# A change to a kernel

A Trainium2 kernel in Tile. Each change is traced through the code before it is run; then its result is given, and at the end why.

## The inputs

From the reference program:

~~~python
kernel_name = 'mk_sandwich_d1_jaxref_r4_da72ca'
_drawn_inputs = setup_inputs
def setup_inputs(seed: int=0):
    np.random.seed(seed)
    _w = jnp.asarray
    def _L0_attn_setup():
        import jax, jax.numpy as jnp
        import numpy as np
        DIM = 256
        DIM_HEAD = 64
        HEADS = DIM // DIM_HEAD
        B, N = (2, 512)
        LN_EPS = 1e-05
        RMS_EPS = 1e-08
        def _rmsnorm(x, gamma):
            d = x.shape[-1]
            norm = jnp.linalg.norm(x, axis=-1, keepdims=True) * d ** (-0.5)
            return x / jnp.maximum(norm, RMS_EPS) * gamma
        def _layernorm(x, gamma, beta):
            mu = jnp.mean(x, axis=-1, keepdims=True)
            var = jnp.var(x, axis=-1, keepdims=True)
            return (x - mu) * jax.lax.rsqrt(var + LN_EPS) * gamma + beta
        key = jax.random.key(seed)
        ks = jax.random.split(key, 8)
        s = DIM ** (-0.5)
        return {'x': jax.random.normal(ks[0], (B, N, DIM), dtype=jnp.float32), 'ln_gamma': jnp.ones((DIM,), jnp.float32), 'ln_beta': jnp.zeros((DIM,), jnp.float32), 'q_gamma': jnp.ones((DIM_HEAD,), jnp.float32), 'k_gamma': jnp.ones((DIM_HEAD,), jnp.float32), 'w_q': jax.random.normal(ks[1], (DIM, DIM), jnp.float32) * s, 'w_k': jax.random.normal(ks[2], (DIM, DIM), jnp.float32) * s, 'w_v': jax.random.normal(ks[3], (DIM, DIM), jnp.float32) * s, 'w_o': jax.random.normal(ks[4], (DIM, DIM), jnp.float32) * s, 'b_o': jnp.zeros((DIM,), jnp.float32)}
    _L0_attn_in = _L0_attn_setup()
    def _L0_ffn_setup():
        import jax, jax.numpy as jnp
        import numpy as np
        B, S, H, E = (2, 2048, 256, 8)
        SCALE = 0.5
        key = jax.random.key(seed)
        k1, k2 = jax.random.split(key)
        x = jax.random.normal(k1, (B, S, H), dtype=jnp.float32)
        gate_w = jax.random.normal(k2, (E, H), dtype=jnp.float32) * 0.02
        coeff = SCALE * (1.0 + 0.05 * jnp.arange(E, dtype=jnp.float32))
        expert_w = coeff[:, None, None] * jnp.eye(H, dtype=jnp.float32)
        return {'x': x, 'gate_w': gate_w, 'expert_w': expert_w}
    _L0_ffn_in = _L0_ffn_setup()
    _d = {'L0_attn_x': _L0_attn_in['x'], 'L0_attn_ln_gamma': _L0_attn_in['ln_gamma'], 'L0_attn_ln_beta': _L0_attn_in['ln_beta'], 'L0_attn_q_gamma': _L0_attn_in['q_gamma'], 'L0_attn_k_gamma': _L0_attn_in['k_gamma'], 'L0_attn_w_q': _L0_attn_in['w_q'], 'L0_attn_w_k': _L0_attn_in['w_k'], 'L0_attn_w_v': _L0_attn_in['w_v'], 'L0_attn_w_o': _L0_attn_in['w_o'], 'L0_attn_b_o': _L0_attn_in['b_o'], 'L0_ffn_gate_w': _L0_ffn_in['gate_w'], 'L0_ffn_expert_w': _L0_ffn_in['expert_w']}
    _x0 = _d['L0_attn_x']
    _d['L0_attn_x'] = jax.random.normal(jax.random.fold_in(jax.random.key(seed), 1), (2, 2048, 256), dtype=_x0.dtype)
    del _x0
    return _d
def setup_inputs(seed=0):
    import zlib
    import numpy as np
    out = dict(_drawn_inputs(seed))
    spreads = {'L0_attn_ln_gamma': (1.0, 0.2),
     'L0_attn_ln_beta': (0.0, 0.1),
     'L0_attn_q_gamma': (1.0, 0.2),
     'L0_attn_k_gamma': (1.0, 0.2),
     'L0_attn_b_o': (0.0, 0.1)}
    factors = {}
    for name, (base, spread) in spreads.items():
        noise = np.random.default_rng([zlib.crc32(name.encode()), seed]).standard_normal(out[name].shape)
        drawn = base * np.exp(spread * noise) if base else spread * noise
        out[name] = jnp.asarray(drawn.astype(out[name].dtype))
    for name, factor in factors.items():
        out[name] = (out[name] * factor).astype(out[name].dtype)
    return out
~~~

## The kernel

This version passes the check below. Parts that the changes do not touch are left out, as marked.

~~~python
from contextlib import ExitStack
import concourse.bass as bass
import concourse.tile as tile
from concourse import mybir
from concourse.masks import make_identity, make_upper_triangular
from concourse._compat import with_exitstack
F32 = mybir.dt.float32
I32 = mybir.dt.int32
U32 = mybir.dt.uint32
AF = mybir.ActivationFunctionType
ALU = mybir.AluOpType
AX = mybir.AxisListType
LN_EPS = 1e-5
RMS_EPS = 1e-8
GAMMA_MAX = 5.0
@with_exitstack
def kernel_body(
    ctx: ExitStack,
    tc: tile.TileContext,
    x: bass.AP,
    ln_gamma: bass.AP,
    ln_beta: bass.AP,
# ... lines 23 to 32 left out
):
    nc = tc.nc
    P = 128
    B, N, D = x.shape
    E = gate_w.shape[0]
    DH = q_gamma.shape[0]
    H = D // DH
    NCH = D // P
    NT = N // P
    NTT = B * NT
    KB = 512
    NKB = N // KB
    QT4 = KB // P
    XG = 4
    HP = P // DH
    const = ctx.enter_context(tc.tile_pool(name="const", bufs=1))
    store = ctx.enter_context(tc.tile_pool(name="store", bufs=1))
# ... lines 50 to 52 left out
    def load_x(g, pool, tag="xg", bufs=2):
        if pool:
            xs[g] = pool.tile([P, XG, D], F32, tag=tag, name=f"x{g}", bufs=bufs)
        else:
            xs[g] = xs[g - 2]
        nc.sync.dma_start(
            out=xs[g],
            in_=x_f[g * XG * P : (g + 1) * XG * P, :].rearrange("(c p) d -> p c d", p=P),
        )
    def x_tile(t):
        return xs[t // XG][:, t % XG, :]
    gq_all = const.tile([P, DH], F32, tag="gq_all", name="gq_all")
    gk_all = const.tile([P, DH], F32, tag="gk_all", name="gk_all")
    nc.sync.dma_start(out=gq_all, in_=q_gamma.partition_broadcast(P))
    nc.sync.dma_start(out=gk_all, in_=k_gamma.partition_broadcast(P))
    load_x(0, store, "xg0", 1)
    def load_raw(raw, src, name):
        w = raw.tile([P, NCH, D], F32, tag="wraw", name=name)
        nc.scalar.dma_start(out=w, in_=src.rearrange("(c p) i -> p c i", p=P))
        return w
    ident = const.tile([P, P], F32, tag="ident", name="ident")
    make_identity(nc, ident)
    eps = const.tile([P, 1], F32, tag="eps", name="eps")
    nc.gpsimd.memset(eps, LN_EPS)
    mhalf = const.tile([P, 2 * H], F32, tag="mhalf", name="mhalf")
    nc.gpsimd.memset(mhalf, -0.5)
    ones = const.tile([P, 1], F32, tag="ones", name="ones")
    nc.gpsimd.memset(ones, 1.0)
    eidx = const.tile([P, E], F32, tag="eidx", name="eidx")
    for e in range(E):
        nc.gpsimd.memset(eidx[:, e : e + 1], float(e - E))
    g_ln = const.tile([P, NCH], F32, tag="g_ln", name="g_ln")
    b_ln = const.tile([P, NCH], F32, tag="b_ln", name="b_ln")
    nc.gpsimd.dma_start(out=g_ln, in_=ln_gamma.rearrange("(c p) -> p c", p=P))
    nc.gpsimd.dma_start(out=b_ln, in_=ln_beta.rearrange("(c p) -> p c", p=P))
    g_q = const.tile([P, 1], F32, tag="g_q", name="g_q")
    g_k = const.tile([P, 1], F32, tag="g_k", name="g_k")
    for r in range(HP):
        nc.gpsimd.dma_start(out=g_q[r * DH : (r + 1) * DH, :], in_=q_gamma.unsqueeze(1))
        nc.gpsimd.dma_start(out=g_k[r * DH : (r + 1) * DH, :], in_=k_gamma.unsqueeze(1))
    g_q8 = const.tile([P, 1], F32, tag="g_q8", name="g_q8")
    nc.gpsimd.tensor_scalar(g_q8, g_q, DH**-0.5, None, ALU.mult)
    bo = const.tile([P, D], F32, tag="bo", name="bo")
    nc.gpsimd.dma_start(out=bo, in_=b_o.partition_broadcast(P))
    gate_raw = const.tile([E, D], F32, tag="gate_raw", name="gate_raw")
    nc.gpsimd.dma_start(out=gate_raw, in_=gate_w)
    gqk = const.tile([P, DH], F32, tag="gqk", name="gqk")
    nc.vector.tensor_tensor(gqk, gq_all, gk_all, ALU.mult)
    gqk2 = const.tile([P, DH], F32, tag="gqk2", name="gqk2")
    nc.vector.tensor_tensor(gqk2, gqk, gqk, ALU.mult)
    gmx2 = const.tile([P, 1], F32, tag="gmx2", name="gmx2")
    nc.vector.tensor_reduce(gmx2, gqk2, AX.X, ALU.max)
    bounded = const.tile([P, 1], I32, tag="bounded", name="bounded")
    nc.vector.tensor_scalar(bounded, gmx2, GAMMA_MAX**2, None, ALU.is_le)
    bound = const.tile([P, 1], F32, tag="bound", name="bound")
    nc.scalar.activation(bound, gmx2, AF.Sqrt, scale=float(DH))
    nbound = const.tile([P, 1], F32, tag="nbound", name="nbound")
    nc.vector.tensor_scalar(nbound, bound, -1.0, None, ALU.mult)
    wqkT = const.tile([P, NCH, 2, D], F32, tag="wqkT", name="wqkT")
    wvT = const.tile([P, NCH, D], F32, tag="wvT", name="wvT")
    woT = const.tile([P, NCH, D], F32, tag="woT", name="woT")
    gateT = const.tile([P, NCH, E], F32, tag="gateT", name="gateT")
    with ExitStack() as s:
        raw = s.enter_context(tc.tile_pool(name="raw_w", bufs=3))
        psum_w = s.enter_context(tc.tile_pool(name="psum_w", bufs=4, space=bass.MemoryType.PSUM))
        def turn_weight(w, dst, name):
            pt = psum_w.tile([P, KB // P, P], F32, tag="ps_w", name=name)
            for ic in range(NCH):
                for oc in range(NCH):
                    nc.tensor.transpose(
                        pt[:, ic * NCH + oc, :], w[:, oc, ic * P : (ic + 1) * P], ident
                    )
            nc.vector.tensor_copy(dst, pt.rearrange("p (i o) c -> p i (o c)", i=NCH))
        wq_raw = load_raw(raw, w_q, "wq_raw")
        wk_raw = load_raw(raw, w_k, "wk_raw")
        turn_weight(wq_raw, wqkT[:, :, 0, :], "pt_wq")
        wv_raw = load_raw(raw, w_v, "wv_raw")
        turn_weight(wk_raw, wqkT[:, :, 1, :], "pt_wk")
        turn_weight(wv_raw, wvT, "pt_wv")
        load_x(1, store, "xg1", 1)
        wo_raw = load_raw(raw, w_o, "wo_raw")
        turn_weight(wo_raw, woT, "pt_wo")
        pt = psum_w.tile([P, KB // P, P], F32, tag="ps_w", name="pt_gate")
        for ic in range(NCH):
            nc.tensor.transpose(
                pt[:, ic, :E], gate_raw[:, ic * P : (ic + 1) * P], ident[:E, :E]
            )
        nc.vector.tensor_copy(gateT, pt[:, :NCH, :E])
    def choose(small, pg, t, pick=None):
        top = small.tile([P, 1], F32, tag="top", name=f"top{t}")
        nc.vector.tensor_reduce(top, pg, AX.X, ALU.max)
        tied = small.tile([P, E], F32, tag="tied", name=f"tied{t}")
        nc.vector.scalar_tensor_tensor(tied, pg, top, eidx, ALU.is_equal, ALU.mult)
        first = small.tile([P, 1], F32, tag="first", name=f"first{t}")
        nc.vector.tensor_reduce(first, tied, AX.X, ALU.min)
        if pick is None:
            pick = small.tile([P, E], F32, tag="pick", name=f"pick{t}")
        nc.vector.tensor_scalar(pick, eidx, first, None, ALU.is_equal)
        return pick
    def turn_expert(w, pt, dst):
        for ic in range(NCH):
            for oc in range(NCH):
                nc.tensor.transpose(
                    pt[:, ic * NCH + oc, :], w[:, oc, ic * P : (ic + 1) * P], ident
                )
        nc.vector.tensor_copy(dst, pt.rearrange("p (i o) c -> p i (o c)", i=NCH))
    def bounded_path():
        psum = path.enter_context(
            tc.tile_pool(name="psum_b", bufs=1, space=bass.MemoryType.PSUM)
        )
        raw = path.enter_context(tc.tile_pool(name="raw_b", bufs=2))
        small = path.enter_context(tc.tile_pool(name="small_b", bufs=8))
        kv = path.enter_context(tc.tile_pool(name="kv", bufs=2))
        path.enter_context(
            tc.manual_schedule(
                engines={
# ... lines 169 to 175 left out
        wk = path.enter_context(tc.tile_pool(name="wk", bufs=2))
        route = path.enter_context(tc.tile_pool(name="route", bufs=1))
        dram = path.enter_context(
            tc.tile_pool(name="dram", bufs=1, space=bass.MemoryType.DRAM)
        )
        weTd = dram.tile([E, P, NCH, D], F32, tag="weTd", name="weTd")
        before = route.tile([P, P], F32, tag="before", name="before")
        make_upper_triangular(nc, before, 1.0, diag=False)
        allones = route.tile([P, P], F32, tag="allones", name="allones")
        nc.gpsimd.memset(allones, 1.0)
        def ramp(n, step, per_partition, name):
            r = route.tile([P, n], F32, tag=name, name=name)
            nc.gpsimd.iota(
                r,
                [[step, n]],
                base=0,
                channel_multiplier=per_partition,
                allow_small_or_imprecise_dtypes=True,
            )
            return r
        col = ramp(P, 1, 0, "col")
        col128 = ramp(NT + E, P, 0, "col128")
        token = ramp(NT, P, 1, "token")
        def ps_m(name):
            return psum.tile([P, KB], F32, tag="ps_m", name=name, bufs=3)
        def ps_s(name):
            return psum.tile([P, HP, KB], F32, tag="ps_s", name=name, bufs=2)
        def rsqrt(dst, src, scale, shift, op):
            n = src.shape[-1]
            t = small.tile([P, 2 * H], F32, tag="rs_t", name="rs_t")
            nc.vector.tensor_scalar(t[:, :n], src, scale, shift, ALU.mult, op)
            nc.gpsimd.tensor_tensor(dst, t[:, :n], mhalf[:, :n], ALU.pow)
        def moments(src, name):
            st = small.tile([P, nc.vector.BN_STATS_DIM], F32, tag="st", name=f"st_{name}")
            nc.vector.bn_stats(st, src)
            mv = small.tile([P, nc.vector.BN_AGGR_DIM], F32, tag="mv", name=f"mv_{name}")
            nc.vector.bn_aggr(mv, st)
            rs = small.tile([P, 1], F32, tag="rs", name=f"rs_{name}")
            return mv, rs
        def norm(src, name, shift=None):
            mv, rs = moments(src, name)
            if shift is None:
                shift = small.tile([P, 1], F32, tag="shift", name=f"shift_{name}")
            if attending:
                rsqrt(rs, mv[:, 1:2], 1.0, LN_EPS, ALU.add)
                nc.gpsimd.tensor_scalar(shift, mv[:, 0:1], rs, -1.0, ALU.mult, ALU.mult)
            else:
                sd = small.tile([P, 1], F32, tag="sd", name=f"sd_{name}")
                nc.scalar.activation(sd, mv[:, 1:2], AF.Sqrt, bias=eps)
                nc.vector.reciprocal(rs, sd)
                nc.vector.tensor_scalar(shift, mv[:, 0:1], rs, -1.0, ALU.mult, ALU.mult)
            return rs, shift
        class Batch:
            def __init__(self, b):
                self.b = b
                self.QT = [None] * NKB
                self.done = set()
                self.KT = kv.tile([P, NCH, N], F32, tag="KT", name=f"KT{b}")
                self.V = kv.tile([P, NT, D], F32, tag="V", name=f"V{b}")
        def project(bt, t):
# ... lines 236 to 240 left out
            xn = wk.tile([P, D], F32, tag="xn", name=f"xn_{n}")
# ... lines 242 to 248 left out
            xnT = wk.tile([P, NCH, P], F32, tag="xnT", name=f"xnT_{n}")
# ... lines 250 to 276 left out
            qk = wk.tile([P, 2 * D], F32, tag="qk", name=f"qk_{n}", bufs=4)
            nc.scalar.copy(qk, pqk)
            nc.scalar.copy(bt.V[:, t, :], pv[:, :D])
            sq = wk.tile([P, 2 * D], F32, tag="sq", name=f"sq_{n}", bufs=1)
            nc.scalar.activation(sq, qk, AF.Square)
            yield
            ss = small.tile([P, 2 * H], F32, tag="ss", name=f"ss_{n}")
            nc.vector.tensor_reduce(
                ss, sq.rearrange("p (g d) -> p g d", d=DH), AX.X, ALU.add
            )
            rn = small.tile([P, 2 * H], F32, tag="rn", name=f"rn_{n}")
            rsqrt(rn, ss, 1.0 / DH, RMS_EPS * RMS_EPS, ALU.max)
            yield
            qk3 = qk.rearrange("p (g d) -> p g d", d=DH)
            nc.vector.tensor_tensor(
                qk3, qk3, rn.unsqueeze(2).to_broadcast([P, 2 * H, DH]), ALU.mult
            )
            yield
            pt = ps_m(f"pt_qk{n}")
            for c in range(2 * NCH):
                nc.tensor.transpose(
                    pt[:, c * P : (c + 1) * P], qk[:, c * P : (c + 1) * P], ident
                )
            cols = bass.ts(t, P)
            qb, j = divmod(t, QT4)
            if bt.QT[qb] is None:
                bt.QT[qb] = kv.tile([P, NCH, KB], F32, tag="QT", name=f"QT{n}", bufs=NKB + 1)
# ... lines 304 to 308 left out
            if bt.b == 0:
                nc.vector.tensor_scalar(qt, pt3[:, :NCH, :], g_q8, None, ALU.mult)
            else:
                nc.scalar.activation(qt, pt3[:, :NCH, :], AF.Copy, scale=g_q8)
            bt.done.add(t)
            yield
        def expert_weights(e):
            w = load_raw(raw, expert_w[e], f"we_raw{e}")
            yield
            yield
            wt = raw.tile([P, NCH, D], F32, tag="wraw", name=f"weT{e}")
            turn_expert(w, ps_m(f"pt_we{e}").rearrange("p (a c) -> p a c", c=P), wt)
            nc.sync.dma_start(out=weTd[e], in_=wt)
            yield
        weD = None
        ring = None
        ring_free = [True] * (NT // NCH)
        def load_experts():
            nonlocal weD, ring
            ring = kv.tile([P, NT, D], F32, tag="V", name="ring")
            weD = kv.tile([P, NCH, E, D], F32, tag="KT", name="weD")
            for e in range(E):
                nc.sync.dma_start(out=weD[:, :, e, :], in_=weTd[e])
            yield
        class Group:
            def __init__(self, name, n):
                self.name, self.T, self.S, self.met = name, n, n + E - 1, 0
                self.picks = route.tile([P, n, E], F32, tag=f"picks{name}", name=f"picks{name}")
                self.pos = route.tile([P, n], U32, tag=f"pos{name}", name=f"pos{name}")
                self.src = route.tile([P, self.S], U32, tag=f"src{name}", name=f"src{name}")
                self.exp = route.tile([P, self.S], I32, tag=f"exp{name}", name=f"exp{name}")
                self.away = route.tile([P, n], F32, tag=f"away{name}", name=f"away{name}")
                rows = dict(x2=n * P, x2n=n * P, fn=self.S * P)
                for k, v in rows.items():
                    setattr(self, k, dram.tile([v, D], F32, tag=k + name, name=k + name))
        def order(gr):
            T, S, n = gr.T, gr.S, gr.name
            ps = ps_m(f"rank{n}")
            picks = gr.picks.rearrange("p t e -> p (t e)")
            nc.tensor.matmul(ps[:, : T * E], before, picks, start=True, stop=True)
            nc.tensor.matmul(ps[:, P : P + T * E], allones, picks, start=True, stop=True)
            rank = ps[:, : T * E].rearrange("p (t e) -> p t e", e=E)
            count = ps[:, P : P + T * E].rearrange("p (t e) -> p t e", e=E)
            def te(name):
                return wk.tile([P, NT, E], F32, tag="te", name=f"{name}{n}", bufs=3)[:, :T, :]
# ... lines 354 to 364 left out
            over = wk.tile([P, E, NT], F32, tag="over", name=f"over{n}", bufs=1)[:, :, :T]
# ... lines 366 to 371 left out
            tiles = small.tile([P, E], F32, tag="tiles", name=f"tiles{n}")
# ... lines 373 to 375 left out
            while k < E:
                more = small.tile([P, E], F32, tag="tiles", name=f"end{k}_{n}")
# ... lines 378 to 381 left out
            start = small.tile([P, E], F32, tag="start", name=f"start{n}")
# ... lines 383 to 390 left out
            pos = small.tile([P, NT], F32, tag="pos", name=f"posf{n}", bufs=1)[:, :T]
# ... lines 392 to 394 left out
            sl = wk.tile([P, NT + E, E - 1], F32, tag="over", name=f"sl{n}", bufs=1)[:, :S, :]
# ... lines 396 to 401 left out
            exp = small.tile([P, NT + E], F32, tag="exp", name=f"expf{n}", bufs=1)[:, :S]
            nc.vector.tensor_reduce(exp, sl, AX.X, ALU.add)
            nc.vector.tensor_copy(gr.exp, exp)
            ge = wk.tile([P, NT, NT + E], F32, tag="ge", name=f"ge{n}", bufs=1)[:, :T, : S + 1]
# ... lines 406 to 411 left out
            tile_1 = small.tile([P, NT], F32, tag="t1", name=f"t1{n}", bufs=1)[:, :T]
            nc.vector.tensor_reduce(tile_1, ge, AX.X, ALU.add)
            row = small.tile([P, NT], F32, tag="row", name=f"row{n}", bufs=1)[:, :T]
            nc.vector.tensor_scalar(row, tile_1, -float(P), float(P), ALU.mult, ALU.add)
            nc.vector.tensor_tensor(row, row, pos, ALU.add)
            ids = wk.tile([P, NT, NT + E], F32, tag="ids", name=f"ids{n}", bufs=1)[:, :T, :S]
# ... lines 418 to 422 left out
            for t in range(0, T, QT4):
                eq = wk.tile([P, 2 * D], F32, tag="qk", name=f"inrow{n}_{t}", bufs=4)
# ... lines 425 to 452 left out
        def places(gr, j):
            n = f"{gr.name}{j}"
            xg = wk.tile([P, D], F32, tag="xgath", name=f"xg{n}", bufs=7)
# ... lines 456 to 484 left out
            xT = wk.tile([P, NCH, P], F32, tag="xT", name=f"xT{n}", bufs=5)
# ... lines 486 to 493 left out
            f = wk.tile([P, D], F32, tag="fl", name=f"f{n}", bufs=5)
# ... lines 495 to 497 left out
            fn = wk.tile([P, D], F32, tag="fn", name=f"fn{n}")
# ... lines 499 to 501 left out
        def collect(gr, t):
            n = f"{gr.name}{t}"
            rows = slice(t * P, (t + 1) * P)
            fn = wk.tile([P, D], F32, tag="fg", name=f"fg{n}")
# ... lines 506 to 513 left out
            x2 = wk.tile([P, D], F32, tag="xr", name=f"x2g{n}")
# ... lines 515 to 517 left out
            o = wk.tile([P, D], F32, tag="o", name=f"og{n}")
# ... lines 519 to 524 left out
        def tokens(bt, qb, j, oTs, rts, gr):
# ... lines 526 to 538 left out
            for c in range(NCH):
                for r in range(HP):
                    z = wk.tile([P, D], F32, tag="y", name=f"y{tt}_{c}_{r}", bufs=3)
# ... lines 542 to 550 left out
            xr = wk.tile([P, D], F32, tag="xr", name=f"xr{tt}")
# ... lines 552 to 554 left out
            else:
                away = small.tile([P, 1], F32, tag="away", name=f"away{tt}")
            scale, _ = norm(y, f"z{tt}", away)
            yield
            x2 = wk.tile([P, D], F32, tag="x2", name=f"x2_{tt}", bufs=4)
# ... lines 560 to 562 left out
            x2n = wk.tile([P, D], F32, tag="x2n", name=f"x2n{tt}", bufs=3)
# ... lines 564 to 574 left out
            xT = wk.tile([P, NCH, P], F32, tag="xT", name=f"xT{tt}", bufs=5)
# ... lines 576 to 595 left out
            EB = KB // D
            for g in range(E // EB):
                pe = ps_m(f"pe{tt}_{g}")
                for c in range(NCH):
                    nc.tensor.matmul(
# ... lines 601 to 606 left out
                for i in range(EB):
                    e = g * EB + i
                    tag = ("f", 2) if e < E - 1 else ("fl", 5)
                    z = wk.tile([P, D], F32, tag=tag[0], name=f"f{tt}_{e}", bufs=tag[1])
                    nc.vector.scalar_tensor_tensor(
# ... lines 612 to 614 left out
                        f,
                        ALU.mult,
                        ALU.add,
                    )
                    f = z
            scale, shift = norm(f, f"f{tt}")
            both = small.tile([P, 1], F32, tag="both", name=f"both{tt}")
            nc.gpsimd.tensor_tensor(both, shift, away, ALU.add)
            yield
            o = wk.tile([P, D], F32, tag="o", name=f"o{tt}")
            nc.vector.scalar_tensor_tensor(o, f, scale, x2, ALU.mult, ALU.add)
            nc.vector.tensor_scalar(o, o, both, None, ALU.add)
            nc.sync.dma_start(out=out_f[tt * P : (tt + 1) * P, :], in_=o)
            yield
        queue, running = [], []
        def early(g):
            firsts.add(g)
            return g
        firsts = set()
        def between(now):
            new = []
            while queue and queue[0][0] <= now:
                new.append(queue.pop(0)[1])
                if new[-1] in firsts:
                    next(new[-1])
            old = running[:]
            running.extend(new)
            for g in old + [g for g in new if g not in firsts]:
                if next(g, running) is running:
                    running.remove(g)
        batches = [Batch(b) for b in range(B)]
        for t in range(NT):
            queue.append((t, project(batches[0], t)))
        steps = [
            (b, qb, c, kc)
# ... lines 650 to 655 left out
        for name, first, n in (("A", 0, NT), ("B", NT, NT - QT4)):
            groups.append(Group(name, n))
            groups[-1].first = first
        queue.append((NT + NT * NKB + 4, load_experts()))
        PAIR = 2
        def fetch(g):
            load_x(g, None)
            yield
        def projected(t):
            return NT + 4 + 3 * t
        for t in range(NT):
            queue.append((projected(t), project(batches[1], t)))
        for g in range(2, NTT // XG):
            last = (g - 1) * XG - 1
            queue.append((last + 1 if last < NT else projected(last - NT) + 1, fetch(g)))
        for e in range(E):
            queue.append((NT + 2 * e, expert_weights(e)))
        queue.sort(key=lambda q: q[0])
        def ready(i):
            b, qb, c, kc = steps[i]
            return batches[b].done.issuperset({kc, *range(qb * QT4, (qb + 1) * QT4)})
        def scores(i):
            b, qb, c, kc = steps[i]
            bt = batches[b]
            s = ps_s(f"s{i}")
            for r in range(HP):
                rows = slice(r * DH, (r + 1) * DH)
                nc.tensor.matmul(
                    s[:, r, :],
                    bt.KT[rows, c, bass.ts(kc, P)],
                    bt.QT[qb][rows, c, :],
                    start=True,
                    stop=True,
                )
            p = wk.tile([P, HP, KB], F32, tag="p", name=f"p{i}", bufs=5)
            nc.scalar.activation(p, s, AF.Exp, bias=nbound)
            return p
        def block_sums(i, acc, rt):
            sm = ps_m(f"sm{i}")
            for r in range(HP):
                for j in range(QT4):
# ... lines 697 to 705 left out
        def add(i, p):
            nonlocal acc, first
            kc = steps[i][3]
            if kc == 0:
                first = p
            elif kc == 1:
                acc = wk.tile([P, HP, KB], F32, tag="acc", name=f"acc{i}", bufs=2)
                nc.vector.tensor_tensor(acc, first, p, ALU.add)
            else:
                nc.vector.tensor_tensor(acc, acc, p, ALU.add)
        def weigh(i, p):
            nonlocal po
            b, qb, c, kc = steps[i]
            if kc == 0:
                po = psum.tile([P, KB], F32, tag="ps_o", name=f"po{i}", bufs=1)
# ... lines 721 to 732 left out
        now = lead = 0
        while not all(ready(i) for i in range(PAIR)):
            between(now)
            now += 1
        held = [scores(i) for i in range(PAIR)]
        for g in range(len(steps) // PAIR):
# ... lines 739 to 745 left out
            for i, p in zip(mine, held):
                add(i, p)
            between(now)
            now += 1
            for i, p in zip(mine, held):
                weigh(i, p)
            held = ahead
            b, qb, c, kc = steps[mine[-1]]
            if kc == NT - 1:
                oT = wk.tile([P, KB], F32, tag="oT", name=f"oT{g}", bufs=4)
                nc.scalar.copy(oT, po)
                rt = small.tile([P, HP * QT4], F32, tag="rt", name=f"rt{g}")
                queue.append((now, block_sums(g, acc, rt)))
                oTs.append(oT)
                rts.append(rt)
                if c == NCH - 1:
                    tt = b * NT + qb * QT4
                    gr = next((g for g in groups if g.first <= tt < g.first + g.T), None)
                    last = gr and tt + QT4 == gr.first + gr.T
                    gap = 2 if last else 4 if then else 1
                    for j in range(QT4):
                        queue.append(
                            (now + 1 + gap * j, tokens(batches[b], qb, j, oTs, rts, gr))
                        )
                    oTs, rts = [], []
                queue.sort(key=lambda q: q[0])
        attending = False
        while queue or running:
            between(now)
            now += 1
    def general_path():
        psum = path.enter_context(
            tc.tile_pool(name="psum_g", bufs=1, space=bass.MemoryType.PSUM)
        )
        raw = path.enter_context(tc.tile_pool(name="raw_g", bufs=2))
        small = path.enter_context(tc.tile_pool(name="small_g", bufs=4))
        gst = path.enter_context(tc.tile_pool(name="gst", bufs=1))
        weT = gst.tile([P, NCH, E, D], F32, tag="weT", name="weT")
        ew_raw = {}
        for g in range(NTT // XG):
            load_x(g, gst, f"g_x{g}", 1)
        def ps_s(name):
            return psum.tile([P, KB], F32, tag="ps_s", name=name, bufs=5)
        def ps_t(name):
            return psum.tile([P, KB // P, P], F32, tag="ps_t", name=name, bufs=2)
        def ps_o(name):
            return psum.tile([P, DH], F32, tag="ps_o", name=name, bufs=1)
        def norm_scalars(src, name):
            st = small.tile([P, nc.vector.BN_STATS_DIM], F32, tag="st", name=f"st_{name}")
            nc.vector.bn_stats(st, src)
            mv = small.tile([P, nc.vector.BN_AGGR_DIM], F32, tag="mv", name=f"mv_{name}")
            nc.vector.bn_aggr(mv, st)
            sd = small.tile([P, 1], F32, tag="sd", name=f"sd_{name}")
            nc.scalar.activation(sd, mv[:, 1:2], AF.Sqrt, bias=eps)
            rs = small.tile([P, 1], F32, tag="rsd", name=f"rsd_{name}")
            nc.vector.reciprocal(rs, sd)
            return mv[:, 0:1], rs
        def layernorm(dst, src, name):
            mean, rs = norm_scalars(src, name)
            nc.vector.tensor_scalar(dst, src, mean, rs, ALU.subtract, ALU.mult)
        ys = [gst.tile([P, D], F32, tag=f"y{t}", name=f"y{t}") for t in range(NTT)]
        with ExitStack() as attn_ctx:
            kv = attn_ctx.enter_context(tc.tile_pool(name="kv", bufs=1))
            wk = attn_ctx.enter_context(tc.tile_pool(name="wk", bufs=2))
            def project(b):
                QT = kv.tile([P, NCH, N], F32, tag="QT", name=f"QT{b}")
                KT = kv.tile([P, NCH, N], F32, tag="KT", name=f"KT{b}")
                V = kv.tile([P, NT, D], F32, tag="V", name=f"V{b}")
                xns, qkns = {}, {}
                def norms(t):
                    n = f"{b}_{t}"
                    x1 = wk.tile([P, D], F32, tag="x1", name=f"x1_{n}")
                    layernorm(x1, x_tile(b * NT + t), f"a{n}")
                    xn = wk.tile([P, D], F32, tag="xn", name=f"xn_{n}")
                    layernorm(xn, x1, f"b{n}")
                    xns[t] = xn
                def products(t):
                    n = f"{b}_{t}"
                    xn = xns.pop(t)
                    pt = ps_t(f"pt_x{n}")
                    for c in range(NCH):
                        nc.tensor.transpose(pt[:, c, :], xn[:, c * P : (c + 1) * P], ident)
                    xnT = wk.tile([P, NCH, P], F32, tag="xnT", name=f"xnT_{n}")
                    for c in range(NCH):
# ... lines 830 to 855 left out
                    sq = wk.tile([P, 2 * D], F32, tag="sq", name=f"sq_{n}", bufs=1)
                    nc.scalar.activation(sq, pqk, AF.Square)
                    ss = small.tile([P, 2 * H], F32, tag="ss", name=f"ss_{n}")
# ... lines 859 to 861 left out
                    sc = small.tile([P, 2 * H], F32, tag="sc", name=f"sc_{n}")
# ... lines 863 to 865 left out
                    nr = small.tile([P, 2 * H], F32, tag="nr", name=f"nr_{n}")
                    nc.scalar.activation(nr, sc, AF.Sqrt)
                    rn = small.tile([P, 2 * H], F32, tag="rn", name=f"rn_{n}")
                    nc.vector.reciprocal(rn, nr)
                    qkn = wk.tile([P, 2 * D], F32, tag="qkn", name=f"qkn_{n}")
                    nc.vector.tensor_tensor(
                        qkn.rearrange("p (g d) -> p g d", d=DH),
                        pqk.rearrange("p (g d) -> p g d", d=DH),
                        rn.unsqueeze(2).to_broadcast([P, 2 * H, DH]),
                        ALU.mult,
                    )
                    qkns[t] = qkn
                def turns(t):
                    n = f"{b}_{t}"
                    qkn = qkns.pop(t)
                    pt = ps_t(f"pt_qk{n}")
                    for c in range(2 * NCH):
                        nc.tensor.transpose(pt[:, c, :], qkn[:, c * P : (c + 1) * P], ident)
                    cols = bass.ts(t, P)
                    nc.vector.tensor_scalar(
                        QT[:, :, cols], pt[:, :NCH, :], g_q, DH**-0.5, ALU.mult, ALU.mult
                    )
                    nc.scalar.activation(
                        KT[:, :, cols], pt[:, NCH : 2 * NCH, :], AF.Copy, scale=g_k
                    )
                for t in range(NT + 2):
# ... lines 892 to 897 left out
                    if b == 0:
                        if t < E:
                            ew_raw[t] = load_raw(raw, expert_w[t], f"g_we_raw{t}")
                        if 0 < t <= E:
                            turn_expert(
                                ew_raw.pop(t - 1), ps_t(f"pt_we{t - 1}"), weT[:, :, t - 1, :]
                            )
                return QT, KT, V
            def attend(b, QT, KT, V):
                osbs = {}
                def scores(qt, h):
                    n = f"{b}_{qt}_{h}"
                    hp, r0 = divmod(h * DH, P)
                    rows = slice(r0, r0 + DH)
                    banks = []
                    mx4 = small.tile([P, NKB], F32, tag="mx4", name=f"mx4_{n}")
                    for c in range(NKB):
                        s = ps_s(f"s{n}_{c}")
                        nc.tensor.matmul(
                            s,
                            QT[rows, hp, bass.ts(qt, P)],
                            KT[rows, hp, bass.ts(c, KB)],
                            start=True,
                            stop=True,
                        )
                        nc.vector.tensor_reduce(mx4[:, c : c + 1], s, AX.X, ALU.max)
                        banks.append(s)
                    nmx = small.tile([P, 1], F32, tag="nmx", name=f"nmx_{n}")
                    nc.vector.tensor_reduce(nmx, mx4, AX.X, ALU.max, negate=True)
                    p = wk.tile([P, N], F32, tag="p", name=f"p_{n}")
                    sum4 = small.tile([P, NKB], F32, tag="sum4", name=f"sum4_{n}")
                    for c in range(NKB):
                        nc.scalar.activation(
                            p[:, bass.ts(c, KB)],
                            banks[c],
                            AF.Exp,
# ... lines 934 to 937 left out
                def values(qt, h, p, sum4):
                    n = f"{b}_{qt}_{h}"
                    G = KB // P
                    pT = wk.tile([P, NT, P], F32, tag="pT", name=f"pT_{n}", bufs=1)
                    po = ps_o(f"po{n}")
                    def weigh(g):
                        for j in range(G):
                            kc = g * G + j
                            nc.tensor.matmul(
                                po,
                                pT[:, kc, :],
                                V[:, kc, h * DH : (h + 1) * DH],
                                start=(kc == 0),
                                stop=(kc == NT - 1),
                            )
# ... lines 953 to 963 left out
                    tot = small.tile([P, 1], F32, tag="tot", name=f"tot_{n}")
                    nc.vector.tensor_reduce(tot, sum4, AX.X, ALU.add)
                    rt = small.tile([P, 1], F32, tag="rt", name=f"rt_{n}")
                    nc.vector.reciprocal(rt, tot)
                    if h == 0:
                        osbs[qt] = wk.tile([P, D], F32, tag="osb", name=f"osb_{b}_{qt}")
# ... lines 970 to 972 left out
                def project_out(qt):
# ... lines 974 to 978 left out
                    oT = wk.tile([P, NCH, P], F32, tag="oT", name=f"oT_{n}")
# ... lines 980 to 1001 left out
        ffn = path.enter_context(tc.tile_pool(name="ffn", bufs=3))
        x2s, x2ns, banks, picks, fs = {}, {}, {}, {}, {}
        def residual(t):
            zn = ffn.tile([P, D], F32, tag="zn", name=f"zn{t}")
            layernorm(zn, ys[t], f"z{t}")
            x2 = ffn.tile([P, D], F32, tag="x2", name=f"x2_{t}", bufs=5)
            nc.gpsimd.tensor_tensor(x2, x_tile(t), zn, ALU.add)
            x2n = ffn.tile([P, D], F32, tag="x2n", name=f"x2n{t}")
            layernorm(x2n, x2, f"y{t}")
            x2s[t], x2ns[t] = x2, x2n
        def experts(t):
# ... lines 1013 to 1015 left out
            xT = ffn.tile([P, NCH, P], F32, tag="xT", name=f"xT{t}")
# ... lines 1017 to 1023 left out
            EB = KB // D
# ... lines 1025 to 1036 left out
        def combine(t):
            f = x2ns.pop(t)
            pick = picks.pop(t)
            EB = KB // D
            for e in range(E):
                g = ffn.tile([P, D], F32, tag="f", name=f"f{t}_{e}", bufs=4)
# ... lines 1043 to 1053 left out
        def finish(t):
            fn = ffn.tile([P, D], F32, tag="fn", name=f"fn{t}")
            layernorm(fn, fs.pop(t), f"f{t}")
            o = ffn.tile([P, D], F32, tag="o", name=f"o{t}")
            nc.gpsimd.tensor_tensor(o, x2s.pop(t), fn, ALU.add)
            nc.sync.dma_start(out=out_f[t * P : (t + 1) * P, :], in_=o)
# ... lines 1060 to 1073 left out
_INS = [
# ... lines 1075 to 1087 left out
_OUTS = [((2, 2048, 256), "float32")]
def kernel(**inputs):
# ... lines 1090 to 1096 left out
    for name in _INS:
        a = _np.ascontiguousarray(inputs[name])
        arrays[f"in_{name}_dram"] = a
        args.append(nc.dram_tensor(f"in_{name}_dram", a.shape, _mybir.dt.from_np(a.dtype), kind="ExternalInput").ap())
    for i, (shape, dtype) in enumerate(_OUTS):
        dt = _mybir.dt.from_np(_np.dtype(dtype))
        args.append(nc.dram_tensor(f"out_{i}_dram", shape, dt, kind="ExternalOutput").ap())
# ... lines 1104 to 1109 left out
~~~

## The check

Each version is built for the chip and then run in the instruction-level simulator with its race detector on. The run must end, and the outputs must be finite and agree with the reference within bounds. A version can fail by a data race, a semaphore race, a deadlock, NaN or inf, wrong values, a read of memory that it has not written, or a refusal by the build. The simulator fills memory that was never written with NaN and refuses most reads of bytes that still belong to an earlier tile. Tile gives a tile its slot at its first write; tiles of one tag take their slots in the order in which the code first writes them, while other ready work may be reordered; a deadlock over slots is found when the kernel is built. The race detector takes semaphore waits and drains, with what follows from them, as order. Queue order serves between TensorE's matmuls and transposes, except in the row-tile case below; on another engine it does not order a compute instruction's write after an earlier compute instruction's read, whatever the distance. It also counts as data races, when nothing orders them, two engines on one PSUM bank and 32-partition quadrant, reads included; two matmuls from different row tiles of one tiling mode into one bank and quadrant; and two Pool instructions in which different Q7 cores both read or both write the same 16 partitions, the cores being counted from each operand's start partition. A wait on an engine's compute instruction covers its earlier compute instructions. Most reads of SBUF or PSUM bytes last written under another tensor's name are refused, padding included.

## Change 1, to the kernel above

~~~diff
--- before.py
+++ after.py
@@ -66,10 +66,18 @@
     nc.sync.dma_start(out=gq_all, in_=q_gamma.partition_broadcast(P))
     nc.sync.dma_start(out=gk_all, in_=k_gamma.partition_broadcast(P))
     load_x(0, store, "xg0", 1)
-    def load_raw(raw, src, name):
+    raw = ctx.enter_context(tc.tile_pool(name="raw_w", bufs=2))
+    def load_raw(raw, src, name, eng=nc.scalar):
         w = raw.tile([P, NCH, D], F32, tag="wraw", name=name)
-        nc.scalar.dma_start(out=w, in_=src.rearrange("(c p) i -> p c i", p=P))
+        eng.dma_start(out=w, in_=src.rearrange("(c p) i -> p c i", p=P))
         return w
+    wq_raw = load_raw(raw, w_q, "wq_raw")
+    wk_raw = load_raw(raw, w_k, "wk_raw")
+    g_ln = const.tile([P, NCH], F32, tag="g_ln", name="g_ln")
+    b_ln = const.tile([P, NCH], F32, tag="b_ln", name="b_ln")
+    nc.sync.dma_start(out=g_ln, in_=ln_gamma.rearrange("(c p) -> p c", p=P))
+    nc.sync.dma_start(out=b_ln, in_=ln_beta.rearrange("(c p) -> p c", p=P))
+    load_x(1, store, "xg1", 1)
     ident = const.tile([P, P], F32, tag="ident", name="ident")
     make_identity(nc, ident)
     eps = const.tile([P, 1], F32, tag="eps", name="eps")
@@ -81,17 +89,11 @@
     eidx = const.tile([P, E], F32, tag="eidx", name="eidx")
     for e in range(E):
         nc.gpsimd.memset(eidx[:, e : e + 1], float(e - E))
-    g_ln = const.tile([P, NCH], F32, tag="g_ln", name="g_ln")
-    b_ln = const.tile([P, NCH], F32, tag="b_ln", name="b_ln")
-    nc.gpsimd.dma_start(out=g_ln, in_=ln_gamma.rearrange("(c p) -> p c", p=P))
-    nc.gpsimd.dma_start(out=b_ln, in_=ln_beta.rearrange("(c p) -> p c", p=P))
     g_q = const.tile([P, 1], F32, tag="g_q", name="g_q")
     g_k = const.tile([P, 1], F32, tag="g_k", name="g_k")
     for r in range(HP):
         nc.gpsimd.dma_start(out=g_q[r * DH : (r + 1) * DH, :], in_=q_gamma.unsqueeze(1))
         nc.gpsimd.dma_start(out=g_k[r * DH : (r + 1) * DH, :], in_=k_gamma.unsqueeze(1))
-    g_q8 = const.tile([P, 1], F32, tag="g_q8", name="g_q8")
-    nc.gpsimd.tensor_scalar(g_q8, g_q, DH**-0.5, None, ALU.mult)
     bo = const.tile([P, D], F32, tag="bo", name="bo")
     nc.gpsimd.dma_start(out=bo, in_=b_o.partition_broadcast(P))
     gate_raw = const.tile([E, D], F32, tag="gate_raw", name="gate_raw")
@@ -112,27 +114,21 @@
     wvT = const.tile([P, NCH, D], F32, tag="wvT", name="wvT")
     woT = const.tile([P, NCH, D], F32, tag="woT", name="woT")
     gateT = const.tile([P, NCH, E], F32, tag="gateT", name="gateT")
+    def turn_weight(w, pt, dst):
+        for ic in range(NCH):
+            for oc in range(NCH):
+                nc.tensor.transpose(
+                    pt[:, ic * NCH + oc, :], w[:, oc, ic * P : (ic + 1) * P], ident
+                )
+        nc.vector.tensor_copy(dst, pt.rearrange("p (i o) c -> p i (o c)", i=NCH))
     with ExitStack() as s:
-        raw = s.enter_context(tc.tile_pool(name="raw_w", bufs=3))
-        psum_w = s.enter_context(tc.tile_pool(name="psum_w", bufs=4, space=bass.MemoryType.PSUM))
-        def turn_weight(w, dst, name):
+        psum_w = s.enter_context(tc.tile_pool(name="psum_w", bufs=2, space=bass.MemoryType.PSUM))
+        for i, (w, name) in enumerate(((wq_raw, "pt_wq"), (wk_raw, "pt_wk"))):
             pt = psum_w.tile([P, KB // P, P], F32, tag="ps_w", name=name)
-            for ic in range(NCH):
-                for oc in range(NCH):
-                    nc.tensor.transpose(
-                        pt[:, ic * NCH + oc, :], w[:, oc, ic * P : (ic + 1) * P], ident
-                    )
-            nc.vector.tensor_copy(dst, pt.rearrange("p (i o) c -> p i (o c)", i=NCH))
-        wq_raw = load_raw(raw, w_q, "wq_raw")
-        wk_raw = load_raw(raw, w_k, "wk_raw")
-        turn_weight(wq_raw, wqkT[:, :, 0, :], "pt_wq")
-        wv_raw = load_raw(raw, w_v, "wv_raw")
-        turn_weight(wk_raw, wqkT[:, :, 1, :], "pt_wk")
-        turn_weight(wv_raw, wvT, "pt_wv")
-        load_x(1, store, "xg1", 1)
-        wo_raw = load_raw(raw, w_o, "wo_raw")
-        turn_weight(wo_raw, woT, "pt_wo")
-        pt = psum_w.tile([P, KB // P, P], F32, tag="ps_w", name="pt_gate")
+            turn_weight(w, pt, wqkT[:, :, i, :])
+    wv_raw = load_raw(raw, w_v, "wv_raw", nc.sync)
+    wo_raw = load_raw(raw, w_o, "wo_raw", nc.sync)
+    def turn_gate(pt):
         for ic in range(NCH):
             nc.tensor.transpose(
                 pt[:, ic, :E], gate_raw[:, ic * P : (ic + 1) * P], ident[:E, :E]
@@ -149,18 +145,10 @@
             pick = small.tile([P, E], F32, tag="pick", name=f"pick{t}")
         nc.vector.tensor_scalar(pick, eidx, first, None, ALU.is_equal)
         return pick
-    def turn_expert(w, pt, dst):
-        for ic in range(NCH):
-            for oc in range(NCH):
-                nc.tensor.transpose(
-                    pt[:, ic * NCH + oc, :], w[:, oc, ic * P : (ic + 1) * P], ident
-                )
-        nc.vector.tensor_copy(dst, pt.rearrange("p (i o) c -> p i (o c)", i=NCH))
     def bounded_path():
         psum = path.enter_context(
             tc.tile_pool(name="psum_b", bufs=1, space=bass.MemoryType.PSUM)
         )
-        raw = path.enter_context(tc.tile_pool(name="raw_b", bufs=2))
         small = path.enter_context(tc.tile_pool(name="small_b", bufs=8))
         kv = path.enter_context(tc.tile_pool(name="kv", bufs=2))
         path.enter_context(
@@ -179,23 +167,35 @@
             tc.tile_pool(name="dram", bufs=1, space=bass.MemoryType.DRAM)
         )
         weTd = dram.tile([E, P, NCH, D], F32, tag="weTd", name="weTd")
+        g_q8 = route.tile([P, 1], F32, tag="g_q8", name="g_q8")
         before = route.tile([P, P], F32, tag="before", name="before")
-        make_upper_triangular(nc, before, 1.0, diag=False)
         allones = route.tile([P, P], F32, tag="allones", name="allones")
-        nc.gpsimd.memset(allones, 1.0)
-        def ramp(n, step, per_partition, name):
-            r = route.tile([P, n], F32, tag=name, name=name)
-            nc.gpsimd.iota(
-                r,
-                [[step, n]],
-                base=0,
-                channel_multiplier=per_partition,
-                allow_small_or_imprecise_dtypes=True,
-            )
-            return r
-        col = ramp(P, 1, 0, "col")
-        col128 = ramp(NT + E, P, 0, "col128")
-        token = ramp(NT, P, 1, "token")
+        col = route.tile([P, P], F32, tag="col", name="col")
+        col128 = route.tile([P, NT + E], F32, tag="col128", name="col128")
+        token = route.tile([P, NT], F32, tag="token", name="token")
+        def four(ps):
+            return ps.rearrange("p (a c) -> p a c", c=P)
+        def turn_values():
+            turn_weight(wv_raw, four(ps_m("pt_wv")), wvT)
+            yield
+        def turn_rest():
+            nc.gpsimd.tensor_scalar(g_q8, g_q, DH**-0.5, None, ALU.mult)
+            yield
+            turn_weight(wo_raw, four(ps_m("pt_wo")), woT)
+            turn_gate(four(ps_m("pt_gate")))
+            yield
+        def tables():
+            make_upper_triangular(nc, before, 1.0, diag=False)
+            nc.gpsimd.memset(allones, 1.0)
+            for r, step, per_partition in ((col, 1, 0), (col128, P, 0), (token, P, 1)):
+                nc.gpsimd.iota(
+                    r,
+                    [[step, r.shape[-1]]],
+                    base=0,
+                    channel_multiplier=per_partition,
+                    allow_small_or_imprecise_dtypes=True,
+                )
+            yield
         def ps_m(name):
             return psum.tile([P, KB], F32, tag="ps_m", name=name, bufs=3)
         def ps_s(name):
@@ -317,7 +317,7 @@
             yield
             yield
             wt = raw.tile([P, NCH, D], F32, tag="wraw", name=f"weT{e}")
-            turn_expert(w, ps_m(f"pt_we{e}").rearrange("p (a c) -> p a c", c=P), wt)
+            turn_weight(w, four(ps_m(f"pt_we{e}")), wt)
             nc.sync.dma_start(out=weTd[e], in_=wt)
             yield
         weD = None
@@ -630,7 +630,7 @@
         def early(g):
             firsts.add(g)
             return g
-        firsts = set()
+        firsts, begun = set(), {}
         def between(now):
             new = []
             while queue and queue[0][0] <= now:
@@ -639,7 +639,11 @@
                     next(new[-1])
             old = running[:]
             running.extend(new)
-            for g in old + [g for g in new if g not in firsts]:
+            due = old + [g for g in new if g not in firsts]
+            begun.update((g, now) for g in new)
+            if now < NT + 4:
+                due.sort(key=lambda g: now - begun[g] != 2)
+            for g in due:
                 if next(g, running) is running:
                     running.remove(g)
         batches = [Batch(b) for b in range(B)]
@@ -657,6 +661,9 @@
             groups.append(Group(name, n))
             groups[-1].first = first
         queue.append((NT + NT * NKB + 4, load_experts()))
+        queue.append((2, turn_values()))
+        queue.append((3, turn_rest()))
+        queue.append((NT + 4, tables()))
         PAIR = 2
         def fetch(g):
             load_x(g, None)
@@ -777,7 +784,6 @@
         psum = path.enter_context(
             tc.tile_pool(name="psum_g", bufs=1, space=bass.MemoryType.PSUM)
         )
-        raw = path.enter_context(tc.tile_pool(name="raw_g", bufs=2))
         small = path.enter_context(tc.tile_pool(name="small_g", bufs=4))
         gst = path.enter_context(tc.tile_pool(name="gst", bufs=1))
         weT = gst.tile([P, NCH, E, D], F32, tag="weT", name="weT")
@@ -790,6 +796,9 @@
             return psum.tile([P, KB // P, P], F32, tag="ps_t", name=name, bufs=2)
         def ps_o(name):
             return psum.tile([P, DH], F32, tag="ps_o", name=name, bufs=1)
+        turn_weight(wv_raw, ps_t("pt_wv"), wvT)
+        turn_weight(wo_raw, ps_t("pt_wo"), woT)
+        turn_gate(ps_t("pt_gate"))
         def norm_scalars(src, name):
             st = small.tile([P, nc.vector.BN_STATS_DIM], F32, tag="st", name=f"st_{name}")
             nc.vector.bn_stats(st, src)
@@ -899,7 +908,7 @@
                         if t < E:
                             ew_raw[t] = load_raw(raw, expert_w[t], f"g_we_raw{t}")
                         if 0 < t <= E:
-                            turn_expert(
+                            turn_weight(
                                 ew_raw.pop(t - 1), ps_t(f"pt_we{t - 1}"), weT[:, :, t - 1, :]
                             )
                 return QT, KT, V
~~~

### Trace

1. Hunks in diff order.
 - Pool `raw_w` moves to `ctx` with bufs=2. `load_raw` gains `eng`. wq and wk load early, `g_ln`/`b_ln` move to the sync queue, and `load_x(1)` comes earlier.
 - The old `g_ln`/`b_ln` loads and the const `g_q8` are removed.
 - `turn_weight(w, pt, dst)` replaces two helpers. `psum_w` has bufs=2. wv and wo load on sync, and the gate turn becomes `turn_gate(pt)`.
 - `turn_expert` and pool `raw_b` are removed.
 - `g_q8` becomes a `route` tile. The tables become tiles filled by generator `tables()`, and `turn_values`, `turn_rest` and `four` are added.
 - `expert_weights` calls `turn_weight`.
 - `between` gets `begun` and a sort for `now < NT + 4`.
 - Three queue entries are added: 2, 3 and NT+4.
 - `raw_g` is removed. The general path turns wv, wo and gate through `ps_t`, and its expert turns use `turn_weight`.

2. Shapes. x is (2, 2048, 256), so N=2048, D=256, NT=16, NCH=2, E=8, KB=512, QT4=4. A `wraw` tile is [128, 2, 256] F32, 2 KiB per partition, so two slots take 4 KiB. The old `raw_b` held the same 4 KiB in the bounded path, and `g_q8` only changes pools. SBUF growth there is nil. In the setup, 4 KiB replaces three slots of 6 KiB.

3. Slots of `wraw` in the setup. The writes come as wq, wk, wv, wo. wq and wk take both slots. Does `wv_raw` on sync wait for something queued behind it? It needs wq's slot, free after the four transposes of `pt_wq`. Those need only wq (scalar queue), `ident` (made before) and a PSUM slot. Nothing they need is behind wv on sync: `load_x(1)`, `g_ln` and `b_ln` precede it. wo follows wk in the same way. This chain moves.

4. PSUM in the setup. `ps_w` is 128×4 F32, 2 KiB, one bank. Two tiles use two slots, so neither waits. The pool closes before `psum_b` opens. `psum_b` takes 3 (`ps_m`) + 2×2 (`ps_s`, [P, 2, 512]) + 1 (`ps_o`) = 8 banks, exactly the eight a partition has. The new turns use the existing `ps_m` tag, so the total stays at 8. The transposes are F32 into F32 PSUM on disjoint columns, and the copy out is VectorE, which may read PSUM. `turn_gate` writes and copies only `pt[:, ic, :E]`, so no unwritten column is read.

5. Python names. `turn_values` and `turn_rest` call `ps_m`, defined later in the same function but before any generator runs. `raw` in both paths now resolves to the outer pool, since no assignment remains in them. `begun.update((g, now) for g in new)` precedes the sort, so each element of `due` has an entry. Generators are hashable. The `tensor_copy(gateT, ...)` line, kept by the diff at eight spaces, falls in `turn_gate` after its loop. All names resolve.

6. The sort, by hand. At now=0 `due` is [p0]. At now=1 it is [p0, p1]. At now=2, old is [p0, p1] and new is [p2, turn_values]; p0 has key False and goes first, giving p0, p1, p2, turn_values. So p0's third segment is traced before `wvT` is written. Does that segment read `wvT`? At now=3 the order is p1, p0, p2, turn_values, p3, turn_rest, so p0's fourth segment follows the `wvT` copy. The pv matmuls and the yields ahead of them lie in project's left-out lines 236–276. Printed lines show only that `nc.scalar.copy(bt.V[:, t, :], pv[:, :D])` follows xn and xnT. A pv product in segment four or later is safe; the printed code does not contradict that placement, nor does it prove it.

7. `g_q8`. The writer is turn_rest's first segment at now=3, on GpSimd from `g_q`, both SBUF. The reader is project's last segment, three printed yields after the V copy. If the V copy is in segment s (counted from 0), p0 reads at now = s+3. For s≥1 that is now≥4, after the write in code order. With s≥3, as step 6 needs, the read is at 6 or later. Closed under the same condition.

8. `woT` and `gateT` are written at now=4. `turn_rest` takes two `ps_m` tiles out of three slots, and each is emptied by a VectorE copy right after its transposes, so no held tile blocks the next. Their consumers sit in `tokens`, queued only after `kc == NT - 1`, far later.

9. `tables()` runs at now=20. `before`, `allones`, `col`, `col128` and `token` are used by `order` and what follows it; `order` needs `picks` filled by `tokens`, which start after the first full 16-kc pass over both `c`. One q block takes 32 steps, 16 pairs; the loop starts only after several `between` calls, and group A waits for its 16 tiles. That is well past 20. The iota counts `r.shape[-1]` are 128, 24 and 16, matching the old arguments. A `tokens` use of these names in left-out lines would still come later than the first q block; its earliest start is the initial readiness count (at least s+7 calls for p3) plus about 16, so after 20.

10. Expert slots. At now=16 `we_raw0` loads; at 18 e0 writes `weT0` and then e1 loads. At 18 the sort puts e0 (begun 16) first, keeping that order. The sequence we_raw0, weT0, we_raw1, weT1 has two slots. wv and wo were last read in this path at now=2 and 4, so both slots can turn over. `weT0` is copied after the transposes have read `we_raw0`. No cycle inside this path.

11. Both paths. `wv_raw` and `wo_raw` are written outside and read in both paths, while each path also rotates `wraw`. Does the release of `wv_raw` wait for the other path's transposes? If releases were counted across both branches, `we_raw0` could never get a slot and the build would report a deadlock. Line 1060 onward, which joins the paths, is left out, and how a release over two branches is placed is not settled here. Within each path taken alone, wv and wo are read before the slots are rewritten. This remains a real risk, not a shown failure.

12. General path slots. `ps_t` has two slots and `ps_t("pt_wv")`, `pt_wo`, `pt_gate` are each emptied in turn. `ew_raw[1]` loads before `ew_raw[0]` is turned, so these two tiles need both slots at once. Reads of `wvT` in `products` follow.

13. Queue waits. `g_ln`/`b_ln` on sync are ordinary tiles whose readers get semaphores from Tile. A DMA is ordered by its completion semaphore whichever queue issues it, as the Trainium skill says on its DMA page, so the changed engine takes no order away.

14. Weighing. No printed line yields a race, an unwritten read or a value error. The riskiest new access is the `wvT` read by project 0, closed by `queue.append((2, turn_values()))` if pv lies in segment four or later. Next is a slot deadlock at build over `wraw` shared by both branches. A pass is forecast, with the deadlock as the main alternative.

Verdict before the run: it passes the check (chance of passing: 62 in 100).

### Result

The version deadlocked.

~~~text
DeadlockException: Deadlock detected!
Tile xr2_1848 (needed by I-1849, InstDMACopy from kernel.py::552) is waiting for a slot of tag 'xr' of pool 'wk' (bufs=2); all of that tag's slots are held by xr0_1480, xr1_1647.
Tile we_raw0_873 (needed by I-874, InstDMACopy from kernel.py::72) is waiting for a slot of tag 'wraw' of pool 'raw_w' (bufs=2); all of that tag's slots are held by wo_raw_144, wv_raw_142.
Tile pv0_14_902 (needed by I-903, InstMatmult from kernel.py::270) is waiting for a slot of tag 'ps_m' of pool 'psum_b' (bufs=3); all of that tag's slots are held by pqk0_14_899, pt_qk0_11_885, pt_x0_15_879.
If the tiles on a line above must be live at the same time, raise bufs= for their tag or give some of them another tag.
  line 1113, in kernel: with _tile.TileContext(nc) as tc:
~~~

## Trying a fix

Step 11 found it: `wo_raw_144` and `wv_raw_142`, written before the paths and read inside them, hold both `wraw` slots (bufs=2), so `we_raw0_873` gets none; the `xr` and `ps_m` lines likely follow from that. Each path must load its own copies, which keeps two slots.

~~~diff
--- before.py
+++ after.py
@@ -127,6 +127,4 @@
             pt = psum_w.tile([P, KB // P, P], F32, tag="ps_w", name=name)
             turn_weight(w, pt, wqkT[:, :, i, :])
-    wv_raw = load_raw(raw, w_v, "wv_raw", nc.sync)
-    wo_raw = load_raw(raw, w_o, "wo_raw", nc.sync)
     def turn_gate(pt):
         for ic in range(NCH):
@@ -174,4 +172,6 @@
         col128 = route.tile([P, NT + E], F32, tag="col128", name="col128")
         token = route.tile([P, NT], F32, tag="token", name="token")
+        wv_raw = load_raw(raw, w_v, "wv_raw", nc.sync)
+        wo_raw = load_raw(raw, w_o, "wo_raw", nc.sync)
         def four(ps):
             return ps.rearrange("p (a c) -> p a c", c=P)
@@ -797,4 +797,6 @@
         def ps_o(name):
             return psum.tile([P, DH], F32, tag="ps_o", name=name, bufs=1)
+        wv_raw = load_raw(raw, w_v, "g_wv_raw", nc.sync)
+        wo_raw = load_raw(raw, w_o, "g_wo_raw", nc.sync)
         turn_weight(wv_raw, ps_t("pt_wv"), wvT)
         turn_weight(wo_raw, ps_t("pt_wo"), woT)
~~~

No `wraw` tile is then read in both paths. In the bounded path the two slots pass from wq and wk to wv and wo, whose last reads are traced at now=2 and 4, before `we_raw0` at 16. No SBUF is added. Remaining risks are the outer pool rotating through both branches and a simulator fault that the deadlock hid; a pass is the likelier outcome. Chance of passing: 76 in 100.

The patched version passed the check.

The pass confirms that loading `wv_raw` and `wo_raw` before the paths and reading them inside blocked the build; the patched version was not run on a chip. The patch cures the fault, but gives up starting those two loads before the paths. "Each path must load its own copies" is too strong: turning both weights before the paths, as the kernel above did, would also free both slots. The general path was built but likely did not run, so the values that its hunk gives are likely unchecked.

## Why change 1 failed

In Tile a tile's release depends on all its accessors, and a conditional block is scheduled as one unit. The bounded path's transposes alone therefore cannot free a slot whose tile was written before the paths, or whose tile the other path still reads. Lines 1060 to 1073, which join the paths, are left out; that the paths are two sides of a conditional is inferred from the printed code, the message and the pass. Before the change, the tiles of `w_q`, `w_k`, `w_v` and `w_o` were loaded and turned inside `with ExitStack() as s:`, and each path opened a pool of its own for the expert weights, so no raw weight tile had readers in both.

On a chip. The build stops while the instructions are being ordered, so no program exists and nothing reaches a chip.

The trace in hindsight. Step 11 asked the right question, then closed it as "a real risk, not a shown failure" because the placement of a release over two branches was taken as unknown. The rule of all accessors settles it, and both readers were printed: `turn_weight(wv_raw, ps_t("pt_wv"), wvT)` and `turn_weight(wv_raw, four(ps_m("pt_wv")), wvT)`.

Step 10 is false where it says that "both slots can turn over": it counted only one path's readers, and not that both tiles are written before the paths. Its "No cycle inside this path" does not rule out the deadlock: both tiles were written before the paths and keep their slots until the paths end.

Steps 6 and 7 left their conditions open, and the passing run agrees with them: the patched version keeps the queue times of `turn_values` and `turn_rest`.

To carry over. When a change shares a rotating pool between two conditional paths, list every reader of each tile allocated before them. A tile written before the paths that the second path reads, whether or not the first reads it too, keeps its slot throughout the first, so the slots left over must suffice there.
